# A change to a kernel

A Trainium2 kernel in Tile for eight cores. Each change is traced through the code before it is run; then its result is given, and at the end why.

## The inputs

From the reference program:

~~~python
kernel_name = 'mk_xattn_seq_d1_seqx_r2_fa052a'
~~~

The reference program's inputs, by name, type and shape, before any split over the cores:

~~~text
x: bfloat16 [16, 512, 640]
ctx_2048: bfloat16 [16, 512, 1024]
L0_xattn_to_q_w: bfloat16 [640, 640]
L0_xattn_to_k_w: bfloat16 [1024, 640]
L0_xattn_to_v_w: bfloat16 [1024, 640]
L0_xattn_to_k_object_w: bfloat16 [1024, 640]
L0_xattn_to_v_object_w: bfloat16 [1024, 640]
L0_xattn_to_k_others_w: bfloat16 [1024, 640]
L0_xattn_to_v_others_w: bfloat16 [1024, 640]
L0_xattn_to_k_ip_w: bfloat16 [1024, 640]
L0_xattn_to_v_ip_w: bfloat16 [1024, 640]
L0_xattn_to_out_w: bfloat16 [640, 640]
L0_xattn_to_out_b: bfloat16 [640]
~~~

## The kernel

This version passes the check below.

~~~python
from contextlib import ExitStack
import concourse.bass as bass
from concourse import mybir
from concourse.libnrt import (
    PhysicalAddress,
    get_dma_mask_from_physical,
    logical_to_physical_core_id,
)
from concourse.masks import make_identity
BF = mybir.dt.bfloat16
F32 = mybir.dt.float32
AF = mybir.ActivationFunctionType
ALU = mybir.AluOpType
AX = mybir.AxisListType
PFX = "L0_xattn_to_"
SCALE = 32.0 ** -0.5
GROUPS = [list(range(8))]
SEGS = [("txt", 0, 77), ("obj", 77, 81), ("oth", 81, 85), ("ip", 85, 512)]
WK = {"txt": PFX + "k_w", "obj": PFX + "k_object_w", "oth": PFX + "k_others_w", "ip": PFX + "k_ip_w"}
WV = {"txt": PFX + "v_w", "obj": PFX + "v_object_w", "oth": PFX + "v_others_w", "ip": PFX + "v_ip_w"}
def input_shard_spec():
    allc = ("core_a", "core_b", "hbm")
    return {"x": (allc, None, None), "ctx_2048": (allc, None, None)}
def send_to_rank0(tc, cc, sem, gather, src, slot_of, store):
    for arm in tc.SwitchCoreId([mybir.EngineType.Pool, mybir.EngineType.SP], n=256):
        rank = arm.logical % 8
        first = arm.logical - rank
        node = arm.node_id_4
        me = int(arm) % 128
        zero = logical_to_physical_core_id(first, node, trn_type="TRN2")
        if rank == 0:
            total = 0
            for r in range(1, 8):
                ps = logical_to_physical_core_id(first + r, node, trn_type="TRN2")
                total += bin(get_dma_mask_from_physical(ps, zero)).count("1")
            cc.wait_inc(sem, total, acquire=[gather])
            store()
        else:
            pa = PhysicalAddress.from_phys(zero, node_id=node)
            cc.remote_dma(
                slot_of(rank), src, remote_sem=sem, pid=pa.pnc, routing_id=pa.rid,
                dma_engine_mask=get_dma_mask_from_physical(me, zero),
            )
def plain_attention(tc, ins, emit_out):
    nc = tc.nc
    x, ctx = ins["x"], ins["ctx_2048"]
    with ExitStack() as st:
        cst = st.enter_context(tc.tile_pool(name="pl_c", bufs=1))
        wp = st.enter_context(tc.tile_pool(name="pl_w", bufs=2))
        io = st.enter_context(tc.tile_pool(name="pl_io", bufs=1))
        wk = st.enter_context(tc.tile_pool(name="pl_t", bufs=2))
        ps = st.enter_context(tc.tile_pool(name="pl_ps", bufs=2, space=bass.MemoryType.PSUM))
        ident = cst.tile([128, 128], BF, name="pl_ident")
        make_identity(nc, ident[:])
        wq = cst.tile([128, 5, 640], BF, name="pl_wq")
        nc.sync.dma_start(out=wq[:], in_=ins[PFX + "q_w"].rearrange("(k p) n -> p k n", p=128))
        wo = cst.tile([128, 5, 640], BF, name="pl_wo")
        nc.sync.dma_start(out=wo[:], in_=ins[PFX + "out_w"].rearrange("(k p) n -> p k n", p=128))
        bias = cst.tile([128, 640], BF, name="pl_bias")
        nc.sync.dma_start(out=bias[:], in_=ins[PFX + "out_b"][:].unsqueeze(0).to_broadcast([128, 640]))
        for b in range(2):
            xs = io.tile([128, 4, 640], BF, name="pl_xs")
            nc.sync.dma_start(out=xs[:], in_=x[b].rearrange("(t p) c -> p t c", p=128))
            cs = io.tile([128, 4, 1024], BF, name="pl_cs")
            nc.sync.dma_start(out=cs[:], in_=ctx[b].rearrange("(t p) c -> p t c", p=128))
            xT = io.tile([128, 5, 512], BF, name="pl_xT")
            cT = io.tile([128, 8, 512], BF, name="pl_cT")
            for dst, srct, n in ((xT, xs, 5), (cT, cs, 8)):
                for k in range(n):
                    for t in range(4):
                        pt = ps.tile([128, 128], BF, name="pl_tp")
                        nc.tensor.transpose(pt[:], srct[:, t, k * 128:(k + 1) * 128], ident[:])
                        nc.vector.tensor_copy(dst[:, k, t * 128:(t + 1) * 128], pt[:])
            QT = io.tile([128, 5, 512], BF, name="pl_QT")
            KT = io.tile([128, 5, 512], BF, name="pl_KT")
            for c in range(5):
                pq = ps.tile([128, 512], F32, name="pl_mm")
                for k in range(5):
                    nc.tensor.matmul(pq[:], wq[:, k, c * 128:(c + 1) * 128], xT[:, k, :], start=(k == 0), stop=(k == 4))
                nc.scalar.copy(QT[:, c, :], pq[:])
            V = io.tile([128, 4, 640], BF, name="pl_V")
            cTm = io.tile([128, 8, 4, 128], BF, name="pl_cTm")
            nc.vector.memset(cTm[:], 0.0)
            for si, (s, lo, hi) in enumerate(SEGS):
                h1 = min(hi, 128)
                nc.vector.tensor_copy(cTm[:, :, si, lo:h1], cT[:, :, lo:h1])
            for s, lo, hi in SEGS:
                w = wp.tile([128, 8, 640], BF, name="pl_wkv")
                nc.sync.dma_start(out=w[:], in_=ins[WK[s]].rearrange("(k p) n -> p k n", p=128))
                for c in range(5):
                    pk = ps.tile([128, 512], F32, name="pl_mm")
                    for k in range(8):
                        nc.tensor.matmul(pk[:, lo:hi], w[:, k, c * 128:(c + 1) * 128], cT[:, k, lo:hi], start=(k == 0), stop=(k == 7))
                    nc.scalar.copy(KT[:, c, lo:hi], pk[:, lo:hi])
            vacc = io.tile([128, 640], F32, name="pl_vacc")
            for si, (s, lo, hi) in enumerate(SEGS):
                w = wp.tile([128, 8, 640], BF, name="pl_wkv")
                nc.sync.dma_start(out=w[:], in_=ins[WV[s]].rearrange("(k p) n -> p k n", p=128))
                for t in range(4 if s == "ip" else 1):
                    for h0 in (0, 320):
                        pv = ps.tile([128, 512], F32, name="pl_mm")
                        for k in range(8):
                            lhs = cTm[:, k, si, :] if t == 0 else cT[:, k, t * 128:(t + 1) * 128]
                            nc.tensor.matmul(pv[:, :320], lhs, w[:, k, h0:h0 + 320], start=(k == 0), stop=(k == 7))
                        if t > 0:
                            nc.vector.tensor_copy(V[:, t, h0:h0 + 320], pv[:, :320])
                        elif si == 0:
                            nc.vector.tensor_copy(vacc[:, h0:h0 + 320], pv[:, :320])
                        elif si < 3:
                            nc.vector.tensor_tensor(vacc[:, h0:h0 + 320], pv[:, :320], vacc[:, h0:h0 + 320], ALU.add)
                        else:
                            nc.vector.tensor_tensor(V[:, 0, h0:h0 + 320], pv[:, :320], vacc[:, h0:h0 + 320], ALU.add)
            for qt in range(4):
                attn = wk.tile([128, 640], BF, name="pl_attn")
                for h in range(20):
                    g, r0 = h // 4, 32 * (h % 4)
                    s_ps = ps.tile([128, 512], F32, name="pl_mm")
                    nc.tensor.matmul(s_ps[:], QT[r0:r0 + 32, g, qt * 128:(qt + 1) * 128], KT[r0:r0 + 32, g, :], start=True, stop=True)
                    m = wk.tile([128, 4], F32, name="pl_m")
                    for si, (s, lo, hi) in enumerate(SEGS):
                        nc.vector.tensor_reduce(m[:, si:si + 1], s_ps[:, lo:hi], AX.X, ALU.max)
                    nm = wk.tile([128, 4], F32, name="pl_nm")
                    nc.vector.tensor_scalar(nm[:], m[:], -SCALE, None, ALU.mult)
                    l = wk.tile([128, 4], F32, name="pl_l")
                    p = wk.tile([128, 512], BF, name="pl_p")
                    for si, (s, lo, hi) in enumerate(SEGS):
                        nc.scalar.activation(p[:, lo:hi], s_ps[:, lo:hi], AF.Exp, bias=nm[:, si:si + 1], scale=SCALE, accum_out=l[:, si:si + 1])
                    rl = wk.tile([128, 4], F32, name="pl_rl")
                    nc.vector.reciprocal(rl[:], l[:])
                    pn = wk.tile([128, 512], BF, name="pl_pn")
                    for si, (s, lo, hi) in enumerate(SEGS):
                        nc.vector.tensor_scalar(pn[:, lo:hi], p[:, lo:hi], rl[:, si:si + 1], None, ALU.mult)
                    pt = ps.tile([128, 4, 128], BF, name="pl_tp")
                    for t in range(4):
                        nc.tensor.transpose(pt[:, t, :], pn[:, t * 128:(t + 1) * 128], ident[:])
                    pT = wk.tile([128, 4, 128], BF, name="pl_pT")
                    nc.vector.tensor_copy(pT[:], pt[:])
                    po = ps.tile([128, 32], F32, name="pl_po")
                    for t in range(4):
                        nc.tensor.matmul(po[:], pT[:, t, :], V[:, t, h * 32:(h + 1) * 32], start=(t == 0), stop=(t == 3))
                    nc.scalar.copy(attn[:, h * 32:(h + 1) * 32], po[:])
                pa = ps.tile([128, 5, 128], BF, name="pl_tp")
                for k in range(5):
                    nc.tensor.transpose(pa[:, k, :], attn[:, k * 128:(k + 1) * 128], ident[:])
                aT = wk.tile([128, 5, 128], BF, name="pl_aT")
                nc.vector.tensor_copy(aT[:], pa[:])
                ob = wk.tile([128, 640], BF, name="pl_ob", bufs=3)
                xb = wk.tile([128, 640], F32, name="pl_xb")
                nc.vector.tensor_tensor(xb[:], xs[:, qt, :], bias[:], ALU.add)
                for h0 in (0, 320):
                    pj = ps.tile([128, 512], F32, name="pl_mm")
                    for k in range(5):
                        nc.tensor.matmul(pj[:, :320], aT[:, k, :], wo[:, k, h0:h0 + 320], start=(k == 0), stop=(k == 4))
                    nc.vector.tensor_tensor(ob[:, h0:h0 + 320], pj[:, :320], xb[:, h0:h0 + 320], ALU.add)
                emit_out(b, qt, ob)
def kernel(tc, ins, outs):
    nc = tc.nc
    out = outs[0].rearrange("b s c -> (b s) c")
    gather = nc.dram_tensor("gather", [8, 8, 128, 640], BF)
    with tc.collective(replica_groups=GROUPS, shared_outs=[gather[:]], sems=8) as cc:
        cc.wait_entry_barrier(synchronizes=[gather[:]])
        def emit_out(b, qt, ob):
            n = b * 4 + qt
            nc.sync.dma_start(out=out[n * 128:(n + 1) * 128, :], in_=ob[:])
            send_to_rank0(tc, cc, cc.sems[n], gather[:, n], ob[:], lambda r: gather[r, n],
                          lambda: nc.sync.dma_start(
                              out=out.rearrange("(r n p) c -> r n p c", r=8, n=8)[1:8, n], in_=gather[1:8, n]))
        plain_attention(tc, ins, emit_out)
~~~

## The check

Each version is built for the chip and then run in the instruction-level simulator with its race detector on. The run must end, and the outputs must be finite and agree with the reference within bounds. A version can fail by a data race, a semaphore race, a deadlock, NaN or inf, wrong values, a read of memory that it has not written, or a refusal by the build. The simulator fills memory that was never written with NaN and refuses most reads of bytes that still belong to an earlier tile. Tile gives a tile its slot at its first write; tiles of one tag take their slots in the order in which the code first writes them, while other ready work may be reordered; a deadlock over slots is found when the kernel is built.

## Change 1, to the kernel above

~~~diff
--- before.py
+++ after.py
@@ -153,6 +153,288 @@
                         nc.tensor.matmul(pj[:, :320], aT[:, k, :], wo[:, k, h0:h0 + 320], start=(k == 0), stop=(k == 4))
                     nc.vector.tensor_tensor(ob[:, h0:h0 + 320], pj[:, :320], xb[:, h0:h0 + 320], ALU.add)
                 emit_out(b, qt, ob)
+Q_W, OUT_W, OUT_B = PFX + "q_w", PFX + "out_w", PFX + "out_b"
+KSEG = ["txt", "obj", "oth"]
+KT_ORDER = [3, 0, 1, 2]
+PE_GHZ = 1.95
+def fast_attention(tc, ins, emit_out):
+    nc = tc.nc
+    x, ctx = ins["x"], ins["ctx_2048"]
+    st = ExitStack()
+    cst = st.enter_context(tc.tile_pool(name="c", bufs=1))
+    big = st.enter_context(tc.tile_pool(name="big", bufs=4))
+    wks_p = st.enter_context(tc.tile_pool(name="wks", bufs=2))
+    qk_p = st.enter_context(tc.tile_pool(name="qk", bufs=2))
+    p_p = st.enter_context(tc.tile_pool(name="p", bufs=46))
+    t_p = st.enter_context(tc.tile_pool(name="t", bufs=3))
+    o_p = st.enter_context(tc.tile_pool(name="o", bufs=2))
+    s_ps = st.enter_context(tc.tile_pool(name="sps", bufs=5, space=bass.MemoryType.PSUM))
+    m_ps = st.enter_context(tc.tile_pool(name="mps", bufs=3, space=bass.MemoryType.PSUM))
+    rl_all = cst.tile([128, 8, 20, 4], F32, name="rl_all")
+    xs = big.tile([128, 2, 16, 160], BF, name="big")
+    cs0 = big.tile([128, 16, 256], BF, name="big")
+    cs1 = big.tile([128, 16, 256], BF, name="big")
+    wvip = big.tile([128, 8, 640], BF, name="big")
+    wq = cst.tile([128, 5, 640], BF, name="wq")
+    wkip = cst.tile([128, 8, 640], BF, name="wkip")
+    wo = cst.tile([128, 5, 640], BF, name="wo")
+    bias = cst.tile([128, 640], BF, name="bias")
+    def tview(dram, n):
+        return dram.rearrange("(qb qi) (cb r) -> cb qi qb r", qi=32, cb=4)
+    def wview(dram, t):
+        return dram.rearrange("(cb t ci) n -> cb ci t n", cb=4, t=t)
+    def load4(eng, dst, view):
+        for cb in range(4):
+            eng.dma_start(out=dst[32 * cb:32 * cb + 32], in_=view[cb])
+    wks = {}
+    def load_wks(ct):
+        for s in KSEG:
+            w = wks_p.tile([128, 8, 128], BF, name="wks_" + s)
+            load4(nc.sync, w, wview(ins[WK[s]], 8)[:, :, :, ct * 128:(ct + 1) * 128])
+            wks[ct, s] = w
+    load4(nc.sync, xs[:, 0], tview(x[0], 5))
+    load4(nc.scalar, cs0, tview(ctx[0], 8))
+    load4(nc.gpsimd, wq, wview(ins[Q_W], 5))
+    load4(nc.gpsimd, wkip, wview(ins[WK["ip"]], 8))
+    load4(nc.sync, cs1, tview(ctx[1], 8))
+    load_wks(0)
+    load4(nc.sync, wvip, wview(ins[WV["ip"]], 8))
+    load_wks(1)
+    ident = cst.tile([128, 128], BF, name="ident")
+    make_identity(nc, ident[:])
+    xT = [cst.tile([128, 5, 512], BF, name=f"xT{b}") for b in range(2)]
+    cT = [cst.tile([128, 8, 512], BF, name=f"cT{b}") for b in range(2)]
+    rem = cst.tile([128, 8, 86], BF, name="rem")
+    txt = cst.tile([128, 8, 154], BF, name="txt")
+    sml = cst.tile([128, 8, 96], BF, name="sml")
+    oo = cst.tile([128, 8, 16], BF, name="oo")
+    nc.gpsimd.memset(sml[:], 0.0)
+    def blk_t(dst, src, t, r):
+        nc.vector.transpose(dst[:, t, :].rearrange("p (a c) -> p a c", c=32), src[:, :, t * 32:(t + 1) * 32])
+    def packs(b):
+        c = cT[b]
+        nc.gpsimd.tensor_copy(rem[:, :, b * 43:(b + 1) * 43], c[:, :, 469:512])
+        nc.gpsimd.tensor_copy(txt[:, :, b * 77:(b + 1) * 77], c[:, :, 0:77])
+        nc.gpsimd.tensor_copy(oo[:, :, b * 4:b * 4 + 4], c[:, :, 77:81])
+        nc.gpsimd.tensor_copy(oo[:, :, 8 + b * 4:8 + b * 4 + 4], c[:, :, 81:85])
+    for t in range(5):
+        blk_t(xT[0], xs[:, 0], t, 160)
+    for t in range(8):
+        blk_t(cT[0], cs0, t, 256)
+    for t in range(8):
+        blk_t(cT[1], cs1, t, 256)
+    packs(0)
+    packs(1)
+    nc.gpsimd.tensor_copy(sml[:, :, 0:26], txt[:, :, 128:154])
+    nc.gpsimd.tensor_copy(sml[:, :, 32:40], oo[:, :, 0:8])
+    nc.gpsimd.tensor_copy(sml[:, :, 64:72], oo[:, :, 8:16])
+    vip = [cst.tile([128, 3, 20, 33], BF, name=f"vip{b}") for b in range(2)]
+    vmix = [cst.tile([128, 4, 20, 33], BF, name=f"vmix{b}") for b in range(2)]
+    srem = cst.tile([128, 20, 33], BF, name="srem")
+    stxt = cst.tile([128, 20, 33], BF, name="stxt")
+    ssml = cst.tile([128, 20, 33], BF, name="ssml")
+    for v in vmix:
+        nc.gpsimd.memset(v[:], 0.0)
+    for v in vip:
+        nc.gpsimd.memset(v[:, :, :, 32:33], 1.0)
+    for v in (srem, stxt, ssml):
+        nc.gpsimd.memset(v[:, :, 32:33], 1.0)
+    QT, KT = {}, {}
+    kts = cst.tile([128, 5, 85], BF, name="kts")
+    def q_proj(b, ct):
+        ps = m_ps.tile([128, 512], F32, name="mm")
+        for k in range(5):
+            nc.tensor.matmul(ps[:], wq[:, k, ct * 128:(ct + 1) * 128], xT[b][:, k, :], start=(k == 0), stop=(k == 4))
+        q = qk_p.tile([128, 512], BF, name=f"QT")
+        nc.vector.tensor_copy(q[:], ps[:])
+        QT[b, ct] = q
+    def k_tile(b, ct):
+        if (b, ct) not in KT:
+            KT[b, ct] = qk_p.tile([128, 512], BF, name=f"KT")
+        return KT[b, ct]
+    def k_ip(b, ct):
+        ps = m_ps.tile([128, 512], F32, name="mm")
+        for k in range(8):
+            nc.tensor.matmul(ps[:, :427], wkip[:, k, ct * 128:(ct + 1) * 128], cT[b][:, k, 85:512], start=(k == 0), stop=(k == 7))
+        kt = k_tile(b, ct)
+        nc.vector.tensor_copy(kt[:, :427], ps[:, :427])
+        if b == 1:
+            nc.gpsimd.tensor_copy(kt[:, 427:512], kts[:, ct, :])
+    def k_small(ct):
+        ps = m_ps.tile([128, 512], F32, name="mm")
+        v = ps[:, :170].rearrange("p (b n) -> p b n", b=2)
+        for s, lo, n, src in (("txt", 0, 77, txt[:, :, :]), ("obj", 77, 4, oo[:, :, 0:8]), ("oth", 81, 4, oo[:, :, 8:16])):
+            w = wks[ct, s]
+            for k in range(8):
+                nc.tensor.matmul(v[:, :, lo:lo + n], w[:, k, :], src[:, k, :].rearrange("p (b n) -> p b n", b=2), start=(k == 0), stop=(k == 7))
+        kt = k_tile(0, ct)
+        nc.vector.tensor_copy(kt[:, 427:512], v[:, 0, :])
+        nc.vector.tensor_copy(kts[:, ct, :], v[:, 1, :])
+        if ct + 2 < 5:
+            load_wks(ct + 2)
+    def v_block(lhs, w, m, dst, h0):
+        ps = m_ps.tile([128, 512], F32, name="mm")
+        for k in range(8):
+            nc.tensor.matmul(ps[:m, :320], lhs[:, k, :], w[:, k, h0:h0 + 320], start=(k == 0), stop=(k == 7))
+        nc.vector.tensor_copy(dst[:m, h0 // 32:h0 // 32 + 10, 0:32], ps[:m, :320].rearrange("p (h d) -> p h d", d=32))
+    def v_small(h0):
+        ps = m_ps.tile([128, 512], F32, name="mm")
+        for k in range(8):
+            for j, s in enumerate(KSEG):
+                nc.tensor.matmul(ps[32 * j:32 * j + 32, :320], sml[:, k, 32 * j:32 * j + 32], wv[s][:, k, h0:h0 + 320], start=(k == 0), stop=(k == 7), tile_position=(0, 32 * j))
+        nc.vector.tensor_copy(ssml[:96, h0 // 32:h0 // 32 + 10, 0:32], ps[:96, :320].rearrange("p (h d) -> p h d", d=32))
+    def v_moves():
+        for b in range(2):
+            nc.sync.dma_start(out=vmix[b][0:43, 0], in_=srem[b * 43:(b + 1) * 43])
+        nc.sync.dma_start(out=vmix[0][43:120, 1], in_=stxt[0:77])
+        nc.sync.dma_start(out=vmix[1][43:94, 1], in_=stxt[77:128])
+        nc.sync.dma_start(out=vmix[1][94:120, 1], in_=ssml[0:26])
+        for b in range(2):
+            nc.sync.dma_start(out=vmix[b][120:124, 2], in_=ssml[32 + 4 * b:36 + 4 * b])
+            nc.sync.dma_start(out=vmix[b][124:128, 3], in_=ssml[64 + 4 * b:68 + 4 * b])
+    P = {}
+    def burst(b, g, kt):
+        tiles = [s_ps.tile([128, 512], F32, name="s") for _ in range(4)]
+        for j in range(4):
+            r = slice(32 * j, 32 * j + 32)
+            nc.tensor.matmul(tiles[j][:], KT[b, g][r, kt * 128:(kt + 1) * 128], QT[b, g][r, :], start=True, stop=True)
+        for j in range(4):
+            p = p_p.tile([128, 512], BF, name="P")
+            nc.scalar.activation(p[:], tiles[j][:], AF.Exp, scale=SCALE)
+            P[b, g, kt, j] = p
+    attn = {}
+    def pv(b, g, qt):
+        if g == 0:
+            attn[b, qt] = o_p.tile([128, 640], BF, name="attn", bufs=5)
+        t = t_p.tile([128, 4, 4, 32], BF, name="t")
+        n = b * 4 + qt
+        qs = slice(qt * 128, (qt + 1) * 128)
+        for u in range(2):
+            ps = m_ps.tile([128, 512], F32, name="mm")
+            o = ps[:, :264].rearrange("p (h s d) -> p h s d", h=2, s=4)
+            for i in range(2):
+                j = 2 * u + i
+                h = 4 * g + j
+                nc.tensor.matmul(o[:, i], P[b, g, 3, j][:, qs], vmix[b][:, :, h, :], start=True, stop=False)
+                for kt in range(3):
+                    nc.tensor.matmul(o[:, i, 0, :], P[b, g, kt, j][:, qs], vip[b][:, kt, h, :], start=False, stop=(kt == 2))
+            rl = rl_all[:, n, 4 * g + 2 * u:4 * g + 2 * u + 2, :]
+            nc.vector.reciprocal(rl, o[:, :, :, 32])
+            nc.vector.tensor_tensor(t[:, 2 * u:2 * u + 2], o[:, :, :, 0:32], rl.unsqueeze(3).to_broadcast([128, 2, 4, 32]), ALU.mult)
+        t2 = t_p.tile([128, 4, 2, 32], BF, name="t2")
+        nc.vector.tensor_tensor(t2[:], t[:, :, 0:2, :], t[:, :, 2:4, :], ALU.add)
+        nc.vector.tensor_tensor(attn[b, qt][:, g * 128:(g + 1) * 128].rearrange("p (h d) -> p h d", d=32), t2[:, :, 0, :], t2[:, :, 1, :], ALU.add)
+    XB = {}
+    def resid(b, qt):
+        xn = o_p.tile([128, 640], BF, name="xn")
+        nc.sync.dma_start(out=xn[:], in_=x[b, qt * 128:(qt + 1) * 128, :])
+        xb = o_p.tile([128, 640], F32, name="xb")
+        nc.gpsimd.tensor_tensor(xb[:], xn[:], bias[:], ALU.add)
+        XB[b, qt] = xb
+    def out_proj(b, qt):
+        pt = m_ps.tile([128, 5, 128], BF, name="mm")
+        for k in range(5):
+            nc.tensor.transpose(pt[:, k, :], attn[b, qt][:, k * 128:(k + 1) * 128], ident[:])
+        aT = o_p.tile([128, 5, 128], BF, name="aT")
+        nc.vector.tensor_copy(aT[:], pt[:])
+        ob = o_p.tile([128, 640], BF, name="ob", bufs=3)
+        for h0 in (0, 320):
+            ps = m_ps.tile([128, 512], F32, name="mm")
+            for k in range(5):
+                nc.tensor.matmul(ps[:, :320], aT[:, k, :], wo[:, k, h0:h0 + 320], start=(k == 0), stop=(k == 4))
+            nc.vector.tensor_tensor(ob[:, h0:h0 + 320], ps[:, :320], XB[b, qt][:, h0:h0 + 320], ALU.add)
+        emit_out(b, qt, ob)
+    wv = {}
+    items = []
+    def add(cost, first, last, fn, *a):
+        items.append((cost, first, last, fn, a))
+    def load_more():
+        for s in KSEG:
+            wv[s] = big.tile([128, 8, 640], BF, name="big")
+            load4(nc.sync, wv[s], wview(ins[WV[s]], 8))
+    def load_rest():
+        load4(nc.sync, xs[:, 1], tview(x[1], 5))
+    load4(nc.scalar, xs[:, 1], tview(x[1], 5))
+    for t in range(5):
+        blk_t(xT[1], xs[:, 1], t, 160)
+    load_more()
+    wo_ = big.tile([128, 8, 640], BF, name="big") if False else wo
+    load4(nc.gpsimd, wo, ins[OUT_W].rearrange("(t cb ci) n -> cb ci t n", t=5, cb=4))
+    nc.gpsimd.dma_start(out=bias[:], in_=ins[OUT_B][:].unsqueeze(0).to_broadcast([128, 640]))
+    def qk(b, ct, last):
+        add(1.35, last - 6, last, q_proj, b, ct)
+        add(1.8, last - 6, last, k_ip, b, ct)
+        if b == 0:
+            add(1.1, last - 6, last, k_small, ct)
+    def vip_items(b, last):
+        for t in range(3):
+            for h0 in (0, 320):
+                add(1.32, 0, last, lambda t=t, h0=h0: v_block(cT[b][:, :, 85 + t * 128:213 + t * 128], wvip, 128, vip[b][:, t], h0))
+    qk(0, 1, 4)
+    vip_items(0, 99)
+    for h0 in (0, 320):
+        add(1.32, 0, 99, lambda h0=h0: v_block(rem, wvip, 86, srem, h0))
+    for h0 in (0, 320):
+        add(1.32, 0, 99, lambda h0=h0: v_block(txt[:, :, 0:128], wv["txt"], 128, stxt, h0))
+    for h0 in (0, 320):
+        add(1.4, 0, 99, v_small, h0)
+    add(0, 0, 99, v_moves)
+    qk(0, 2, 8)
+    for qt in range(4):
+        add(.58, 5, 99, pv, 0, 0, qt)
+    qk(0, 3, 12)
+    for qt in range(4):
+        add(.58, 9, 99, pv, 0, 1, qt)
+    qk(0, 4, 16)
+    for qt in range(4):
+        add(.58, 13, 99, pv, 0, 2, qt)
+    qk(1, 0, 20)
+    for qt in range(4):
+        add(.58, 17, 99, pv, 0, 3, qt)
+    vip_items(1, 99)
+    qk(1, 1, 24)
+    for qt in range(4):
+        add(0, 18, 99, resid, 0, qt)
+        add(.58, 21, 99, pv, 0, 4, qt)
+        add(2.0, 21, 99, out_proj, 0, qt)
+    for g in range(4):
+        if g < 3:
+            qk(1, g + 2, 28 + 4 * g)
+        for qt in range(4):
+            add(.58, 25 + 4 * g, 99, pv, 1, g, qt)
+    with tc.manual_schedule(engines={mybir.EngineType.PE}):
+        q_proj(0, 0)
+        k_ip(0, 0)
+        k_small(0)
+        left = list(items)
+        total = sum(i[0] for i in left)
+        done = 0.0
+        for n in range(40):
+            b, g, kt = n // 20, n % 20 // 4, KT_ORDER[n % 4]
+            rest = []
+            for it in left:
+                if it[2] <= n:
+                    it[3](*it[4])
+                    done += it[0]
+                else:
+                    rest.append(it)
+            left = rest
+            burst(b, g, kt)
+            goal = total * (n + 1) / 40 + min(n + 1, 39 - n, 8) * 0.6
+            while left and done + left[0][0] / 2 <= goal:
+                pick = next((i for i, it in enumerate(left) if it[1] <= n), None)
+                if pick is None:
+                    break
+                it = left.pop(pick)
+                it[3](*it[4])
+                done += it[0]
+        for it in left:
+            it[3](*it[4])
+        for qt in range(4):
+            resid(1, qt)
+            pv(1, 4, qt)
+            out_proj(1, qt)
+    return rl_all, st
 def kernel(tc, ins, outs):
     nc = tc.nc
     out = outs[0].rearrange("b s c -> (b s) c")
@@ -165,4 +447,5 @@
             send_to_rank0(tc, cc, cc.sems[n], gather[:, n], ob[:], lambda r: gather[r, n],
                           lambda: nc.sync.dma_start(
                               out=out.rearrange("(r n p) c -> r n p c", r=8, n=8)[1:8, n], in_=gather[1:8, n]))
-        plain_attention(tc, ins, emit_out)
+        rl_all, st = fast_attention(tc, ins, emit_out)
+        st.close()
~~~

### Trace

1. The diff, in its order:
 - Constants `Q_W`, `OUT_W`, `OUT_B`, `KSEG`, `KT_ORDER`, `PE_GHZ`.
 - Pools of `fast_attention`: `c`, `big` (4), `wks` (2), `qk` (2), `p` (46), `t` (3), `o` (2, with overrides); PSUM `sps` (5) and `mps` (3).
 - Block loads, DVE 32×32 transposes, Pool packs, and the V tiles `vip`, `vmix`, `srem`, `stxt`, `ssml`.
 - Projections, `burst`, `pv`, `resid`, `out_proj`.
 - An item list paced over 40 bursts, with PE under `manual_schedule`.
 - `kernel` calls `fast_attention` and closes its pools; `emit_out` and its semaphores are unchanged.

2. Does SBUF fit? Bytes per partition:
 - `c`: rl_all 2560, wq 6400, wkip 10240, wo 6400, bias 1280, ident 256, xT 10240, cT 16384, rem 1376, txt 2464, sml 1536, oo 256, vip 7920, vmix 10560, three V tiles 3960, kts 850. Sum 82682.
 - big 40960, wks 12288, qk 4096, p 47104, t 4608, o 6400+2560+5120+2560+3840 = 20480.
 - Total 212218. Rounding each tile to 32 bytes adds 102, giving 212320. The Trainium skill puts usable space at about 208 KiB. It fits with about 500 bytes left, one `P` buffer short of overflow. PSUM is 5 + 3 = 8 one-bank slots.

3. Do the block transposes match the weights? `tview` puts token 32·qb+qi at partition 32·cb+qi, with channel cb·160+r for x. The transpose of r = 32t..32t+31 leaves channel cb·160+32t+ci on partition 32·cb+ci. `wview` `(cb t ci)` gives the same row. For ctx the block is 256 and t is 8, again equal. `attn` is transposed on PE in ordinary 128-channel chunks, and `wo` uses `(t cb ci)`, the ordinary layout. They agree.

4. Are keys and values lined up? KT columns 0:427 are context 85:512, and 427:512 are the 85 small keys. Key tile 3 covers 384:512: 43 ip keys (context 469:512), 77 txt at rows 43:120, obj at 120:124, oth at 124:128. `rem` takes 469:512, and `v_moves` fills exactly those rows. Batch 1's txt is 51 rows from `stxt[77:128]` plus 26 from `ssml[0:26]`, which hold txt 128:154. Column 32 is one in the sources, and the other `vmix` bytes are zeroed by `nc.gpsimd.memset(v[:], 0.0)`. All four sums are therefore per segment, and every byte read has a writer.

5. Are PSUM groups cut short by another start? In `pv`, head i=1 opens only after head i=0 has made all four of its matmuls; the start clears bits, not data. The segment-0 adds land on columns whose bits their own start matmul set. `k_small` runs its three groups one after another. `v_small` interleaves three groups, but each owns one 32-partition quadrant, and the Trainium skill's PSUM page calls such groups independent. Burst row tiles write four separate `s` banks, so they do not collide.

6. Can `big` reuse corrupt? First writes go xs, cs0, cs1, wvip, then the three `wv` tiles. Both halves of `xs` are loaded and `xT[1]` is transposed before `load_more()` in the code. The three new tiles take the slots of xs and the two cs tiles, whose readers do not need `wv`. No cycle.

7. Can the PE order deadlock over `QT`/`KT`? The item costs total 85.55, so a burst earns 2.139 plus slack.
 - n=0: goal 2.74, q_proj(0,1) and k_ip(0,1). n=1: k_small and the first vip block.
 - n=7: both v_small halves have run by here, then v_moves and q_proj(0,2). Burst 7 is already issued and group 0's bursts ended at 3, so a slot is free.
 - q_proj(0,3) lands at 10, (0,4) at 13, (1,0) at 16, (1,1) at 23, (1,2) at 28, (1,3) at 31, (1,4) at 35. Each old owner has finished its bursts by then. Forced `it[2] <= n` items run before their burst.

8. Can 46 `P` slots deadlock? A group's 16 tiles go free only after its fourth `pv`.
 - Group (0,0): the fourth pv follows burst 10, with 44 tiles live. The next groups finish at n=13, 16 and 18, with lower peaks.
 - Group (0,4): n=24 runs pv 0 and out_proj 0; n=25 pv 1; n=26 out_proj 1 and pv 2; n=27 has goal 64.69 and reaches pv 3 at check 64.53. Burst 27 raises the count to 112−64 = 48, so two exps wait.
 - Does PE wait on them? Burst 27's four matmuls need only four of five `s` banks. PE then runs out_proj(0,2) and pv(0,4,3), which use `mm` banks and older P tiles. That frees 16 before burst 28 needs `s` slots. This closes.

9. Later `P` peaks. n=28 forces qk(1,2), reaching 67.97. At n=29 out_proj(0,3) needs 68.97 against 68.9625, so it slips to 30. pv(1,0,2) and (1,0,3) then follow burst 31, where the count is again 128−80 = 48 with two exps waiting. The same argument holds, because the readers of (1,0) need no new P. Group (1,1) clears at 34 with 44 live, and (1,2) at 38 with 44.

10. Other slots. `attn` has five buffers; all of batch 0 is consumed by out_proj(0,3), which precedes pv(1,0,0). `xb` and `xn` alternate with out_proj. `wks` for ct+2 is loaded after k_small(ct)'s matmuls. `kts[:, ct]` is written by k_small(ct) before k_ip(1,ct) reads it.

11. Operand legality. Pool's compute touches only SBUF, such as `kts`, `xn`, `bias`, packs, memsets. DVE takes one PSUM input with one SBUF input. PSUM tiles are written by PE alone, in fp32 or as a unit-step bf16 transpose of even length. DMA touches no PSUM.

12. Sends. `emit_out` still runs n = 0..7 in order, once each, on `cc.sems[n]`, with the same sources and totals. Rank 0's wait can delay its Pool and SP, yet peers wait on nothing from rank 0 after the entry barrier. No cycle arises.

13. Range. `nc.scalar.activation(p[:], tiles[j][:], AF.Exp, scale=SCALE)` drops the maximum. The inputs' scale is in lines left out; fp32 exp holds unless a scaled score passes about 88, and no printed line points there.

14. Forecast: no fault follows. The riskiest access is the 47th live `P` tile at burst 27, closed by `add(.58, 21, 99, pv, 0, 4, qt)` reaching qt 3 before burst 28. The thin space margin and the unshifted exp are the remaining doubts.

Verdict before the run: it passes the check (chance of passing: 82 in 100).

### Result

The version passed the check.

## Why change 1 passed

A near version deadlocked:

~~~text
concourse.bass_interp.DeadlockException: Deadlock detected!
Tile P_715 (needed by I-716, InstActivation from kernel.py::303) is waiting for a slot of tag 'P' (without tag= or offset=, a tile's tag is its name) of pool 'p' (bufs=36); all of that tag's slots are held by P_349, P_351, P_353, P_355, P_373, P_375, P_377, P_379, P_442, P_444, P_446, P_448, P_478, P_480, P_482, P_484, P_504, P_506, P_508, P_510, P_540, P_542, P_544, P_546, P_576, P_578, P_580, P_582, P_602, P_604, P_606, P_608, P_699, P_701, P_703, P_705.
[cut]
~~~

From that version to this one:

~~~diff
--- before.py
+++ after.py
@@ -166,5 +166,5 @@
     wks_p = st.enter_context(tc.tile_pool(name="wks", bufs=2))
     qk_p = st.enter_context(tc.tile_pool(name="qk", bufs=2))
-    p_p = st.enter_context(tc.tile_pool(name="p", bufs=36))
+    p_p = st.enter_context(tc.tile_pool(name="p", bufs=46))
     t_p = st.enter_context(tc.tile_pool(name="t", bufs=3))
     o_p = st.enter_context(tc.tile_pool(name="o", bufs=2))
@@ -421,5 +421,5 @@
             left = rest
             burst(b, g, kt)
-            goal = total * (n + 1) / 40
+            goal = total * (n + 1) / 40 + min(n + 1, 39 - n, 8) * 0.6
             while left and done + left[0][0] / 2 <= goal:
                 pick = next((i for i, it in enumerate(left) if it[1] <= n), None)
~~~

The place most likely to break is the `P` pool. The code frees a group's 16 tiles only at its fourth `pv`, and PE keeps the written order, so that `pv` must come before PE runs out of `s` slots.

In this version, slack of up to 4.8 from `min(n + 1, 39 - n, 8) * 0.6` puts the fourth `pv` of group (0,0) after burst 10, with 44 tiles live. Bursts 27 and 31 reach 48 against 46. Two exps then wait, but the freeing `pv` comes before the next burst and needs only `mm` banks and older tiles.

The near version's message shows 36 held tiles in nine sets of four, most likely bursts 0 to 8. `P_715` is then burst 9's first tile. Work costing 24.5 stands ahead of the first `pv`, and the old goal is 21.39 after burst 9 and 25.67 after burst 11. Burst 9's unread `s` tiles hold four of five banks, so burst 10 stalls PE ahead of that `pv`.

Both hunks count, by hand and not run. With 46 buffers and the old goal, the fourth `pv` follows burst 14, when 60 tiles would be needed. With 36 and the new goal, it still follows burst 10.

On a chip. No chip run of this version is shown, and a pass in the simulator leaves that open.

The trace in hindsight. Steps 8 and 9 decided it. Recounting the item list gives the same 85.55, the same placements and peaks of 44 and 48. Step 2's 212218 bytes and step 7's `QT`/`KT` placements also recount.

Step 12 is too loose in "Rank 0's wait can delay its Pool and SP": `cc.wait_inc` here executes nothing and itself holds no engine. The store that reads `gather`, issued on SP, waits for the count. The conclusion of no cycle stands.

Step 13 rested on the left-out scale of the inputs. The pass settles the unshifted exp for these inputs, and that step 2's total fits for this build.

To carry over. When a manually ordered engine paces producers and consumers by a cost budget, count live tiles at each group's last reader. Then check that this reader comes before the next instruction that needs a slot held by the stalled work.
